# A change to a kernel

A Trainium2 kernel in raw Bass for eight cores. Each change is traced through the code before it is run; then its result is given, and at the end why.

## The inputs

From the reference program:

~~~python
kernel_name = 'mk_prb_d2_jaxref_r8_466ff4'
~~~

The reference program's inputs, by name, type and shape, before any split over the cores:

~~~text
L0_attn_u: float32 [2, 1024, 256]
L0_attn_W_in: float32 [256, 1288]
L0_attn_conv_w: float32 [768, 4]
L0_attn_conv_b: float32 [768]
L0_attn_dt_bias: float32 [8]
L0_attn_A_log: float32 [8]
L0_attn_D_param: float32 [8]
L0_attn_norm_w: float32 [512]
L0_attn_W_out: float32 [512, 256]
L0_ffn_w_gate_up: float32 [2048, 256]
L0_ffn_w_proj: float32 [256, 1024]
L1_attn_W_qkv: float32 [768, 256]
L1_attn_b_qkv: float32 [768]
L1_attn_W_out: float32 [256, 256]
L1_attn_b_out: float32 [256]
L1_ffn_weight: float32 [256, 256]
L1_ffn_bias: float32 [256]
L1_ffn_ln_gamma: float32 [256]
L1_ffn_ln_beta: float32 [256]
~~~

## The kernel

This version passes the check below. Parts that the changes do not touch are left out, as marked.

~~~python
from contextlib import ExitStack
import concourse.bass as bass
from concourse import mybir
F32 = mybir.dt.float32
BF16 = mybir.dt.bfloat16
F16 = mybir.dt.float16
ALU = mybir.AluOpType
ACT = mybir.ActivationFunctionType
AX = mybir.AxisListType
P = 128
B, L, D = 2, 1024, 256
NCORES = 8
KD = D // P
SPAN = 512
SPANS = L // SPAN
TT = SPAN // P
NT = L // P
DI, DS, NH, HD, TAPS = 512, 128, 8, 64, 4
CONV = DI + 2 * DS
NXC, NZ = CONV // P, DI // P
FH = 1024
NJ = FH // P
GROUP = 64
# ... lines 24 to 99 left out
QK_COLS = [2 * QS, SPAN, SPAN]
HSUM, YSUM = 2 * P, 2 * P + TT
FILLERS = [
# ... lines 103 to 109 stand in the diff
     ([("second", 0, 2), ("proj", 1, 1), ("proj", 1, 2)], [("proj", 1, 3)] + [("mix", 1, i) for i in range(TT)])],
]
FILLER_WORK = [
    [([], [("turn", 1, 0)]),
     ([("dt", 1, 0)], [("conv", 1, 0)]),
     ([("conv", 1, 1)], []),
     ([], [("proj", 0, 0)])],
    [([], []),
     ([], [("turnq", 0, 0)]),
# ... lines 119 to 125 stand in the diff
    + [("turnq", 1, 0), ("look", 0, 2), ("look", 0, 3), ("q", 1, 0)]
    + [("look", 0, 4), ("second", 1, 0), ("look", 0, 5), ("k", 1, 1)]
    + [("look", 0, 6), ("look", 0, 7), ("second", 1, 1), ("k", 1, 2)]
# ... lines 129 to 133 left out
def build(nc, u, W_in, conv_w, conv_b, dt_bias, A_log, D_param, norm_w, W_out0, w_gate_up, w_proj,
          W_qkv, b_qk, b_v, W_out1, b_out1, w_ffn, b_ffn, gamma, beta, own, unseen1, unseen2, out):
    with ExitStack() as ctx:
        def sb(name, shape, dt=F32):
            return ctx.enter_context(nc.sbuf_tensor(name, shape, dt))
        def sem(name):
            return ctx.enter_context(nc.semaphore(name))
# ... lines 141 to 143 left out
        wo0 = sb("wo0", [P, NZ, D])
        wqkvT = sb("wqkvT", [P, KD, 3 * D])
        xd_mem = sb("xd_mem", [P, NZ * SPAN])
# ... lines 147 to 158 left out
        mhalf = sb("mhalf", [P, NT])
        all_ones = sb("all_ones", [P, P])
        cw = sb("cw", [P, NXC, TAPS])
        cb = sb("cb", [P, NXC])
        nw = sb("nw", [P, NZ])
        dpar = sb("dpar", [P, NZ])
# ... lines 165 to 171 left out
        x = sb("x", [P, NT, D])
        xn = sb("xn", [P, TT, D])
# ... lines 174 to 180 left out
        zs_mem = sb("zs_mem", [P, NZ * SPAN])
        raw = [arena_a[:, m * NXC * (SPAN + 3):(m + 1) * NXC * (SPAN + 3)].rearrange(
            "p (i t) -> p i t", i=NXC) for m in range(2)]
        cv = arena_a[:, 2 * NXC * (SPAN + 3):].rearrange("p (i t) -> p i t", i=NXC)
        prob = [xs_mem[:, SPAN * n:SPAN * (n + 1)] for n in range(NPROB)]
        decay = [arena_b[:, 1024 * k:1024 * (k + 1)].rearrange("p (h l) -> p h l", h=NH) for k in range(2)]
        edec = [arena_b[:, 1024 * (2 + k):1024 * (3 + k)].rearrange("p (h l) -> p h l", h=NH) for k in range(2)]
        bca = [arena_b[:, 1024 * (4 + k):1024 * (5 + k)].rearrange("p (h l) -> p h l", h=NH) for k in range(2)]
        yf = arena_b[:, 6144:8192].rearrange("p (i t) -> p i t", i=NZ)
# ... lines 190 to 195 left out
        vext = arena_c[:, :].rearrange("p (t h c) -> p t h c", t=NT, h=AH)
        xs = xs_mem[:, :].rearrange("p (i t) -> p i t", i=NXC)
# ... lines 198 to 201 left out
        zs = zs_mem[:, :].rearrange("p (i t) -> p i t", i=NZ)
        xd = xd_mem[:, :].rearrange("p (i t) -> p i t", i=NZ)
# ... lines 204 to 212 left out
        btok, gm = arena_d[:, 0:128], arena_d[:, 128:256]
        xw, sdec = arena_d[:, 768:1280], arena_d[:, 1280:1792]
        state = arena_d[:, 1792:2816].rearrange("p (m e) -> p m e", m=2)
        yv = arena_d[:, 2816:3328].rearrange("p (i t) -> p i t", i=NZ)
        ysq = arena_d[:, 3328:3840].rearrange("p (i t) -> p i t", i=NZ)
# ... lines 218 to 227 left out
        dtv = h32[:, :, 0:P]
        dtok = sb("dtok", [P, TT, 2 * NH])
        stats = sb("stats", [P, NT, 6])
# ... lines 231 to 236 stand in the diff
        mm = ctx.enter_context(nc.psum_tensor("mm", [P, 4, 512], F32))
        bank_t = ctx.enter_context(nc.psum_tensor("bank_t", [P, 512], F32))
        bank_g = ctx.enter_context(nc.psum_tensor("bank_g", [P, 512], F32))
        bank_y = ctx.enter_context(nc.psum_tensor("bank_y", [P, 512], F32))
        bank_s = ctx.enter_context(nc.psum_tensor("bank_s", [P, 512], F32))
        acum_d = nc.dram_tensor("acum_d", [NT, NH * P], F32).ap()
# ... lines 243 to 246 left out
def setup_weights(nc, g):
    sem = g.sem
# ... lines 249 to 255 left out
    scale = [half_words(m) for m in (g.arena_b[:, 6144:7168], g.arena_b[:, 7168:8192], g.arena_a[:, 5138:6162])]
    quantised_to = [g.wguT[:, 0, :], g.wguT[:, 1, :], g.wpT[:, :, :].rearrange("p j d -> p (j d)")]
    sum_banks = [g.bank_t, g.bank_y, g.bank_s, g.bank_g]
# ... lines 259 to 280 left out
    def load(sp, x_loaded):
# ... lines 282 to 286 left out
        sp.dma_start(g.win[:, :, 0:2 * DI + 2 * DS + NH], g.W_in.rearrange("(k p) n -> p k n", p=P)).then_inc(ld_win, 16)
# ... lines 288 to 312 left out
    def constants(pool):
# ... lines 314 to 316 left out
        pool.memset(g.win[:, :, 2 * DI + 2 * DS + NH:], 0.0).then_inc(cleared, 1)
# ... lines 318 to 338 left out
    def to_bf16(act, p):
        act.wait_ge(ld_gu[p], 16)
        nc.scalar.copy(wb[p], stage[p]).then_inc(wb_ready[p], 1)
# ... lines 342 to 344 left out
    def first_root(pool):
        pool.wait_ge(first_var, 1)
        nc.gpsimd.tensor_tensor(g.rstd[:, 0:TT], g.veps[:, 0:TT], g.mhalf[:, 0:TT], ALU.pow).then_inc(first_rstd, 1)
    def signed_scale(dve, p):
        dve.wait_ge(guarded, p + 1)
        dve.wait_ge(sign_ready, p + 1)
        nc.vector.tensor_tensor(signed[p], signed[p], scale[p], ALU.mult).then_inc(sized, 1)
# ... lines 352 to 355 left out
    def sizes(act, p):
        act.wait_ge(ld_gu[p], 16)
        nc.scalar.activation(size[p], stage[p], ACT.Abs, scale=2.0).then_inc(size_ready, 1)
    def signs(act, p):
        nc.scalar.activation(signed[p], stage[p], ACT.Sign).then_inc(sign_ready, 1)
    def means(act, p):
        for n in range(4 * p, 4 * (p + 1)):
            act.wait_ge(sums_ready, n + 1)
            nc.scalar.activation(scale[p][:, 512 * (n % 4):512 * (n % 4 + 1)], sum_banks[n % 4][:, :], ACT.Copy,
                                 scale=0.5 / GROUP).then_inc(scale_ready, 1)
    def scaled_outputs(act):
        for i in range(NZ):
            nc.scalar.activation(g.wo0[:, i, :], g.wo0[:, i, :], ACT.Copy, scale=g.nw[:, i:i + 1]).then_inc(wo0_scaled, 1)
# ... lines 369 to 388 left out
    def banks_read(pe):
        pe.wait_ge(f_ready, 2)
        pe.wait_ge(bo_ready, 1)
        pe.wait_ge(wo0_scaled, NZ)
    def keep(dve, p):
        dve.wait_ge(scale_ready, 4 * (p + 1))
        nc.vector.tensor_scalar(scale[p], scale[p], 1e-8, None, ALU.max).then_inc(guarded, 1)
        dve.wait_ge(guarded, p + 1)
        nc.vector.tensor_tensor(size[p], size[p], scale[p], ALU.is_gt).then_inc(kept, 1)
    def straight_through(engine, ops, p):
        engine.wait_ge(kept, p + 1)
        engine.wait_ge(sized, p + 1)
        ops.tensor_tensor(signed[p], size[p], signed[p], ALU.mult).then_inc(joined, 1)
# ... lines 402 to 415 left out
    def rates(dve):
        dve.wait_ge(aexp_ready, 1)
        nc.vector.tensor_scalar(g.nega[:, :], aexp, -1.0, None, ALU.mult).then_inc(nega_ready, 1)
# ... lines 419 to 422 left out
    def ffn_weights(dve):
        dve.wait_ge(fsum_full, 1)
        nc.vector.tensor_scalar(fhalf, g.bank_s[:, 0:1], 0.5 / (D * D), 0.5e-5, ALU.mult, ALU.add).then_inc(f_ready, 1)
        nc.vector.tensor_scalar(fneg, g.bank_s[:, 0:1], -0.5 / (D * D), -0.5e-5, ALU.mult, ALU.add).then_inc(f_ready, 1)
# ... lines 427 to 436 left out
def layer_norm_stats(nc, dve, g, src, norm_no, s, ln_stat, ln_var):
    for i in range(TT):
        nc.vector.bn_stats(g.stats[:, TT * s + i, :], src[:, i, :]).then_inc(ln_stat, 1)
    for i in range(TT):
        dve.wait_ge(ln_stat, 2 * TT * norm_no + i + 1)
        nc.vector.bn_aggr(g.mv[:, TT * s + i, :], g.stats[:, TT * s + i, :]).then_inc(ln_stat, 1)
    dve.wait_ge(ln_stat, 2 * TT * (norm_no + 1))
    cols = slice(TT * s, TT * (s + 1))
    nc.vector.tensor_scalar(g.veps[:, cols], g.mv[:, cols, 1], 1e-5, None, ALU.add).then_inc(ln_var, 1)
def layer_norm_apply(nc, dve, g, src, norm_no, s, ln_rstd, xn_ready):
    dve.wait_ge(ln_rstd, norm_no + 1)
    for i in range(TT):
        t = TT * s + i
        nc.vector.tensor_scalar(g.xn[:, i, :], src[:, i, :], g.mv[:, t, 0:1], g.rstd[:, t:t + 1],
                                ALU.subtract, ALU.mult).then_inc(xn_ready, 1)
def one_sequence(nc, m):
    g = type("Mem", (), m)
    sem = g.sem
    x_loaded, x_out = [sem("x_loaded0"), sem("x_loaded1")], sem("x_out")
    setup = setup_weights(nc, g)
    ln_stat, ln_var, ln_rstd, xn_ready = sem("ln_stat"), sem("ln_var"), sem("ln_rstd"), sem("xn_ready")
# ... lines 458 to 464 left out
    conv_first, conv_tap, xs_ready, halo_ready = (
        sem("conv_first"), sem("conv_tap"), sem("xs_ready"), sem("halo_ready"))
    decay_rel, decay_ready, edec_ready, wend_diff, wend_exp = (
# ... lines 468 to 475 stand in the diff
    hsq_ready, hacc_ready = sem("hsq_ready"), sem("hacc_ready")
    ysq_ready, ysq2_ready, yacc_ready = sem("ysq_ready"), sem("ysq2_ready"), sem("yacc_ready")
# ... lines 478 to 493 left out
    order = [("turn", 0, k) for k in range(KD)] + [("dt", 0, 0)] + [("conv", 0, i) for i in range(NXC)]
    for span in range(SPANS):
        order += [("z", span, i) for i in range(NZ)]
# ... lines 497 to 502 left out
    ring = ["dve" if kind in ("up", "proj", "mix", "q", "k", "look") else "act" for kind, _, _ in order]
# ... lines 504 to 510 left out
    def filled(engine, tile):
        engine.wait_ge(mm_full, place[tile] + 1)
# ... lines 513 to 516 left out
        before = [n for n in range(place[tile]) if slot_of(n) == slot_of(place[tile])]
# ... lines 518 to 533 left out
    bank_t, bank_g, bank_y, bank_s, mm = g.bank_t, g.bank_g, g.bank_y, g.bank_s, g.mm
# ... lines 535 to 537 left out
    with nc.Block() as block:
        @block.sync
        def _(sp):
            setup.load(sp, x_loaded)
            for s in range(SPANS):
                sp.wait_ge(acum_ready, s + 1)
                for cc in range(TT):
                    sp.dma_start(g.acum_d[TT * s + cc, :].rearrange("(h t) -> h t", h=NH),
                                 g.dtv[VW * cc:VW * cc + NH, 1, :]).then_inc(acum_stored[cc], 16)
# ... lines 547 to 586 left out
            for s in range(SPANS):
                if s:
                    sp.wait_ge(yv_ready, NZ * NT)
# ... lines 590 to 592 left out
                if s == 0:
                    sp.wait_ge(xs_ready, NXC * SPANS)
# ... lines 595 to 611 left out
        def _(pool):
# ... lines 613 to 631 left out
            def norm_root(norm_no, s):
                inverse_root(norm_no + 1, slice(TT * s, TT * s + TT), g.veps, g.rstd, ln_var, ln_rstd)
            setup.constants(pool)
            setup.first_root(pool)
            norm_root(0, 1)
            setup.value_bias(pool)
            setup.small_products(pool)
# ... lines 639 to 644 stand in the diff
                for cc in range(TT):
                    c = TT * s + cc
                    if cc:
# ... lines 648 to 650 left out
                    if s:
                        heads = slice(HG * cc, HG * (cc + 1))
                        pool.wait_ge(xs_ready, NXC * SPANS)
# ... lines 654 to 663 left out
            filled(pool, ("proj", SPANS - 1, TT - 1))
# ... lines 665 to 671 left out
            def last_root(part):
                tiles = LAST_TILES[part]
                inverse_root(3 + part, slice(TT + tiles.start, TT + tiles.stop), g.veps, g.rstd, ln_var, ln_rstd)
# ... lines 675 to 688 left out
            pool.wait_ge(y_full, NT)
            for f in range(TT):
                if f == 0:
                    pool.wait_ge(ln_rstd, 2 + len(LAST_TILES))
# ... lines 693 to 699 left out
        def _(act):
            def decay_exponents(c, heads):
                cc, s = c % TT, c // TT
                act.wait_ge(bca_loaded[c % 2], 16 * (c // 2 + 1))
                act.wait_ge(dtok_ready, s + 1)
                if c >= 2:
                    act.wait_ge(y_full, c - 1)
                for h in heads:
                    nc.scalar.activation(g.decay[c % 2][:, h, :], g.bca[c % 2][:, h, :], ACT.Relu, scale=-1.0,
                                         bias=g.dtok[:, cc, h:h + 1]).then_inc(decay_rel, 1)
            def decay_to_end(c):
                act.wait_ge(wend_diff, c + 1)
                if c:
                    act.wait_ge(xw_ready, c)
# ... lines 714 to 717 left out
            def decay_between(c):
                act.wait_ge(decay_rel, NH * (c + 1))
                nc.scalar.activation(g.decay[c % 2], g.decay[c % 2], ACT.Exp, scale=-1.0).then_inc(decay_ready, 1)
            def decay_from_start(c):
                act.wait_ge(bca_loaded[c % 2], 16 * (c // 2 + 1))
                if c >= 2:
                    act.wait_ge(y_full, c - 1)
                nc.scalar.activation(g.edec[c % 2], g.bca[c % 2], ACT.Exp).then_inc(edec_ready, 1)
            def take_first_high():
                act.wait_ge(xnT_ready, KD)
                for k in range(KD):
                    nc.scalar.copy(g.xhi[:, k, :], bank_of(("turn", 0, k))).then_inc(act_read, 1)
            def take_turned(s, k):
                tile = ("turn", s, k)
# ... lines 732 to 735 left out
                nc.scalar.copy(g.xnT[:, k, :], bank_of(tile)).then_inc(xnT_ready, 1)
                if k == KD - 1:
                    for kk in range(KD):
                        nc.scalar.copy(g.xhi[:, kk, :], bank_of(("turn", s, kk))).then_inc(act_read, 1)
            def take_dt(s):
# ... lines 741 to 745 left out
                nc.scalar.activation(g.dtv[:, 1, :], bank_of(tile)[:, 0:P], ACT.Abs, bias=g.dtb[:, 0:1]).then_inc(dt_act, 1)
                nc.scalar.activation(g.dtv[:, 0, :], bank_of(tile)[:, 0:P], ACT.Relu, bias=g.dtb[:, 0:1]).then_inc(act_read, 1)
                act.wait_ge(dt_act, 3 * s + 1)
                nc.scalar.activation(g.dtv[:, 1, :], g.dtv[:, 1, :], ACT.Exp, scale=-1.0).then_inc(dt_act, 1)
                act.wait_ge(dt_act, 3 * s + 2)
                nc.scalar.activation(g.dtv[:, 1, :], g.dtv[:, 1, :], ACT.Ln, bias=1.0).then_inc(dt_act, 1)
            def take_conv(s, i):
                tile = ("conv", s, i)
                filled(act, tile)
                if s:
                    act.wait_ge(xs_ready, NXC * s)
                nc.scalar.copy(g.raw[s % 2][:, i, 3:3 + SPAN], bank_of(tile)).then_inc(conv_first, 1)
                nc.scalar.activation(g.cv[:, i, :], bank_of(tile), ACT.Identity, bias=g.cb[:, i:i + 1],
                                     scale=g.cw[:, i, 3:4]).then_inc(act_read, 1)
            def take_turned1(s, k):
                tile = ("turn1", s, k)
                filled(act, tile)
                if k == 0:
                    filled(act, ("up", SPANS - 1, NJ - 1))
                    act.wait_ge(xs_ready, NXC * SPANS)
                nc.scalar.copy(xn_of(g, s)[:, k, :], bank_of(tile)).then_inc(act_read, 1)
            def take_own(s, _):
# ... lines 768 to 770 left out
                nc.scalar.copy(g.xqT[:, s, :, :], bank).then_inc(xqT_ready, 1)
                for kk in range(KD):
                    last = nc.scalar.activation(g.xgf[:, s, kk, :], bank[:, kk, :], ACT.Identity, bias=g.bet[:, kk:kk + 1],
                                                scale=g.gam[:, kk:kk + 1])
# ... lines 775 to 779 left out
                nc.scalar.copy(g.xghi[:, s, :, :], g.xgf[:, s, :, :]).then_inc(xghi_ready, 1)
            def take_values(t):
                act.wait_ge(v_const, 2)
                act.wait_ge(v_full, t + 1)
                nc.scalar.copy(g.vext[:, t, :, 0:AD], (bank_g, bank_y)[t % 2][:, 0:D].rearrange(
                    "p (h d) -> p h d", d=AD)).then_inc(v_read, 1)
            def second_part(s, idx):
# ... lines 787 to 789 left out
                nc.scalar.copy(qkp(g, idx, 1)[:, 0:n], g.hsq[:, qn % 2, 0:n]).then_inc(q2_ready, 1)
            def take_qk(s, idx):
                tile, qn, n = ("k" if idx else "q", s, idx), 3 * s + idx, QK_COLS[idx]
                filled(act, tile)
                if s:
                    act.wait_ge(qk_stored[idx], 16 * (3 if idx else 6) * s)
                if idx == 0:
                    for f in range(2):
                        last = nc.scalar.activation(qkp(g, idx, 0)[:, QS * f:QS * (f + 1)], bank_of(tile)[:, QS * f:QS * (f + 1)],
                                                    ACT.Identity, bias=g.bqk[:, f:f + 1])
                else:
                    last = nc.scalar.activation(qkp(g, idx, 0), bank_of(tile), ACT.Identity, bias=g.bqk[:, 1 + idx:2 + idx])
                last.then_inc(q1_ready, 1)
            take = {"turn": take_turned, "dt": lambda s, _: take_dt(s), "conv": take_conv,
# ... lines 804 to 823 left out
            setup.means(act, 2)
            take_conv(0, 4)
            setup.signs(act, 2)
# ... lines 827 to 837 stand in the diff
                        act.wait_ge(yf_ready, TT * s)
# ... lines 839 to 850 stand in the diff
                        act.wait_ge(yv_ready, NZ * TT * s)
                    else:
                        act.wait_ge(setup.bv_full, 1)
                    nc.scalar.activation(g.xd[:, i, :], g.xs[:, i, :], ACT.Copy, scale=g.dpar[:, i:i + 1]).then_inc(xd_ready, 1)
                def high_part(j):
                    hn = NJ * s + j
                    h_made(act, hn)
                    if s and j == 0:
                        filled(act, ("proj", s - 1, TT - 1))
                    nc.scalar.copy(g.hhi[:, j, :], g.h32[:, hn % 3, :]).then_inc(hhi_ready, 1)
# ... lines 861 to 872 left out
                for j in range(NJ):
                    hn = NJ * s + j
                    filled(act, ("gate", s, j))
                    if hn >= 2:
                        h_made(act, hn - 2)
                    nc.scalar.activation(g.hsil[:, hn % 2, :], bank_of(("gate", s, j)), ACT.Silu).then_inc(act_read, 1)
# ... lines 879 to 889 stand in the diff
                    act.wait_ge(yf_ready, c + 1)
                    if c:
                        act.wait_ge(ysq2_ready, c)
                    nc.scalar.activation(g.ysq[:, :, :], g.yf[:, :, P * (c % TT):P * (c % TT + 1)], ACT.Square).then_inc(ysq_ready, 1)
                for cc in range(TT):
                    if s == 0:
                        fill_in(FILLERS[s][cc][0])
                    if cc + 1 < TT:
                        decay_to_end(TT * s + cc + 1)
# ... lines 899 to 904 stand in the diff
                    fill_in(FILLERS[s][cc][1])
                    if s and cc == 0:
                        for i in range(NZ):
# ... lines 908 to 917 left out
            def exponentials(n):
# ... lines 919 to 923 left out
                nc.scalar.activation(g.prob[n % NPROB][:, 0:width], score_banks[n % 3][:, 0:width], ACT.Exp,
                                     scale=1.0 / 4.0).then_inc(exp_done, 1)
            def take_sums(c):
# ... lines 927 to 929 left out
                nc.scalar.copy(g.osb[:, c % 2, :], bank_s[:, QS * (c % TT):QS * (c % TT + 1)]).then_inc(osb_ready, 1)
# ... lines 931 to 938 left out
        def _(dve):
            def layer_norm(norm_no, s, src):
                layer_norm_stats(nc, dve, g, src, norm_no, s, ln_stat, ln_var)
                layer_norm_apply(nc, dve, g, src, norm_no, s, ln_rstd, xn_ready)
            def span_of_x(s):
                return g.x[:, TT * s:TT * (s + 1), :]
            wide_h = [P, NH, HD]
            def low_turned(s):
                for k in range(KD):
                    evacuated(dve, ("turn", s, k))
                    nc.vector.tensor_tensor(g.xlo[:, k, :], g.xnT[:, k, :], g.xhi[:, k, :], ALU.subtract).then_inc(xlo_ready, 1)
            def step_sizes(s):
# ... lines 951 to 954 left out
                nc.vector.tensor_scalar(g.dtv[:, 0, :], g.dtv[:, 2, :], g.nega[:, 0:1], None, ALU.mult).then_inc(dt_ready, 1)
                dve.wait_ge(dt_ready, 2 * s + 2)
                nc.vector.tensor_tensor_scan(g.dtv[:, 1, :], g.all_ones[:, :], g.dtv[:, 0, :], 0.0, ALU.mult, ALU.add).then_inc(acum_ready, 1)
            def convolve(s, i):
                cn = NXC * s + i
                evacuated(dve, ("conv", s, i))
                dve.wait_ge(conv_first, cn + 1)
                if i == 0 and s:
                    nc.vector.tensor_copy(g.raw[1][:, :, 0:3], g.raw[0][:, :, SPAN:SPAN + 3]).then_inc(halo_ready, 1)
                    dve.wait_ge(halo_ready, s)
                for w in range(TAPS - 1):
                    if w:
                        dve.wait_ge(conv_tap, 3 * cn + w)
                    nc.vector.scalar_tensor_tensor(
                        out=g.cv[:, i, :], in0=g.raw[s % 2][:, i, w:w + SPAN], scalar=g.cw[:, i, w:w + 1],
                        in1=g.cv[:, i, :], op0=ALU.mult, op1=ALU.add).then_inc(conv_tap, 1)
            def convolve_pair(first):
# ... lines 972 to 975 left out
                for w in range(TAPS - 1):
                    for m, i in enumerate(pair):
                        if w:
                            dve.wait_ge(conv_tap, 3 * first + 2 * (w - 1) + m + 1)
                        nc.vector.scalar_tensor_tensor(
                            out=g.cv[:, i, :], in0=g.raw[0][:, i, w:w + SPAN], scalar=g.cw[:, i, w:w + 1],
                            in1=g.cv[:, i, :], op0=ALU.mult, op1=ALU.add).then_inc(conv_tap, 1)
# ... lines 983 to 988 left out
            def add_projected(s, i):
                t, tile = TT * s + i, ("proj", s, i)
# ... lines 991 to 993 left out
                nc.vector.scalar_tensor_tensor(out=g.x[:, t, :], in0=bank_of(tile)[:, 0:D], scalar=g.rss[:, TT + i:TT + i + 1],
                                               in1=g.x[:, t, :], op0=ALU.mult, op1=ALU.add).then_inc(dve_read, 1)
            def add_mixed(s, i):
# ... lines 997 to 1000 left out
                nc.vector.scalar_tensor_tensor(out=g.x[:, t, :], in0=bank_of(tile)[:, 0:D], scalar=g.rss[:, i:i + 1],
                                               in1=g.x[:, t, :], op0=ALU.mult, op1=ALU.add).then_inc(dve_read, 1)
            def gate_output(c):
                s, cc = divmod(c, TT)
                dve.wait_ge(y_full, c + 1)
                if c:
                    dve.wait_ge(yf_ready, c)
                dve.wait_ge(xd_ready, NZ * (s + 1))
                nc.vector.tensor_tensor(g.yv[:, :, :], bank_y[:, :].rearrange("p (i t) -> p i t", i=NZ),
                                        g.xd[:, :, P * cc:P * (cc + 1)], ALU.add).then_inc(yv_ready, NZ)
                dve.wait_ge(yv_ready, NZ * (c + 1))
                if s and cc == 0:
                    filled(dve, ("mix", s - 1, TT - 1))
                nc.vector.tensor_tensor(g.yf[:, :, P * cc:P * (cc + 1)], g.yv[:, :, :],
                                        g.zs[:, :, P * cc:P * (cc + 1)], ALU.mult).then_inc(yf_ready, 1)
            def decay_state(c):
                dve.wait_ge(over_chunk, c + 1)
                if c:
                    dve.wait_ge(state_ready, c)
                    nc.vector.tensor_tensor(g.sdec[:, :].rearrange("p (h e) -> p h e", h=NH),
                                            g.state[:, (c - 1) % 2, :].rearrange("p (h e) -> p h e", h=NH),
                                            g.wend[:, 2, :].unsqueeze(2).broadcast_to(wide_h), ALU.mult).then_inc(sdec_ready, 1)
# ... lines 1023 to 1050 left out
            def maximum(part, h):
                tile = ("look", part, h)
                filled(dve, tile)
# ... lines 1054 to 1060 left out
            def split_max(n):
# ... lines 1062 to 1067 left out
                nc.vector.tensor_scalar(m0, top, -1.0, None, ALU.mult).then_inc(m_split, 1)
                dve.wait_ge(m_split, 4 * n + 1)
                nc.vector.scalar_tensor_tensor(out=rest, in0=top, scalar=-1.0, in1=m0, op0=ALU.mult,
# ... lines 1071 to 1078 left out
            def take_max(n):
                rows = MROWS * len(batch(n)[1])
                bank_t_full(dve, "max", n)
# ... lines 1082 to 1091 stand in the diff
                dve.wait_ge(yf_ready, c + 1)
                dve.wait_ge(ysq2_ready, c)
                dve.wait_ge(yacc_ready, c)
                nc.vector.tensor_tensor(g.ysq[:, :, :], yc, yc, ALU.mult).then_inc(ysq_ready, 1)
# ... lines 1096 to 1099 left out
            def mean_square(i):
                tile = ("mix", 1, i)
                filled(dve, tile)
                if i == 0:
                    evacuated(dve, ("mix", 0, TT - 1))
                nc.vector.tensor_scalar(g.vss[:, i:i + 1], bank_of(tile)[:, D:D + 1], 1.0 / DI, 1e-5, ALU.mult,
                                        ALU.add).then_inc(yss_var, 1)
            def late_stats(part):
                tiles, base = LAST_TILES[part], 4 * TT + 2 * LAST_TILES[part].start
                for i in tiles:
                    evacuated(dve, ("mix", 1, i))
                    nc.vector.bn_stats(g.stats[:, TT + i, :], g.x[:, TT + i, :]).then_inc(ln_stat, 1)
                for n, i in enumerate(tiles):
                    dve.wait_ge(ln_stat, base + n + 1)
                    nc.vector.bn_aggr(g.mv[:, TT + i, :], g.stats[:, TT + i, :]).then_inc(ln_stat, 1)
                cols = slice(TT + tiles.start, TT + tiles.stop)
                dve.wait_ge(ln_stat, base + 2 * len(tiles))
                nc.vector.tensor_scalar(g.veps[:, cols], g.mv[:, cols, 1], 1e-5, None, ALU.add).then_inc(ln_var, 1)
            def late_apply(part):
                dve.wait_ge(ln_rstd, 3 + part)
                filled(dve, ("turnq", 0, 0))
                for i in LAST_TILES[part]:
                    t = TT + i
                    nc.vector.tensor_scalar(g.xn[:, i, :], g.x[:, t, :], g.mv[:, t, 0:1], g.rstd[:, t:t + 1],
                                            ALU.subtract, ALU.mult).then_inc(xn_ready, 1)
            work = {"turn": lambda s, _: low_turned(s), "dt": lambda s, _: step_sizes(s), "conv": convolve,
                    "turnq": lambda s, _: low_own(s), "k": split_qk, "q": split_qk,
                    "third": lambda s, i: third_part(3 * s + i), "look": maximum, "split": split_first,
                    "max": lambda _, n: take_max(n), "proj": add_projected}
            def by_token(s):
                dve.wait_ge(dtok_turned, s + 1)
                if s:
                    dve.wait_ge(decay_rel, NH * TT * s)
                turned = bank_g[:, 0:2 * P].rearrange("p (a c r) -> p a c r", a=2, c=TT)
                nc.vector.tensor_copy(g.dtok[:, :, :].rearrange("p c (a h) -> p a c h", a=2),
                                      turned[:, :, :, 0:NH]).then_inc(dtok_ready, 1)
                dve.wait_ge(dtok_ready, s + 1)
                end_decay(TT * s)
            def take_first_turned():
                for k in range(KD):
                    filled(dve, ("turn", 0, k))
                    nc.vector.tensor_copy(g.xnT[:, k, :], bank_of(("turn", 0, k))).then_inc(xnT_ready, 1)
            setup.first_norm_stats(dve, x_loaded)
            dve.wait_ge(x_loaded[1], 16)
            layer_norm_stats(nc, dve, g, span_of_x(1), 0, 1, ln_stat, ln_var)
# ... lines 1145 to 1147 left out
            layer_norm_apply(nc, dve, g, span_of_x(1), 0, 1, ln_rstd, xn_ready)
# ... lines 1149 to 1164 left out
            setup.signed_scale(dve, 2)
            setup.straight_through(dve, nc.vector, 2)
            setup.out_bias(dve)
# ... lines 1168 to 1174 stand in the diff
                    nc.vector.tensor_tensor(g.hlo[:, j, :], g.h32[:, hn % 3, :], g.hhi[:, j, :], ALU.subtract).then_inc(hlo_ready, 1)
                def add_square(j):
                    dve.wait_ge(hsq_ready, (NJ - 1) * s + j)
                    dve.wait_ge(hacc_ready, NJ * s + j)
                    nc.vector.tensor_tensor(g.hacc[:, :], g.hacc[:, :], g.hsq[:, j % 2, :], ALU.add).then_inc(hacc_ready, 1)
                def steps_times_x(c):
                    cc = c % TT
                    dve.wait_ge(x_turned, c + 1)
                    if c >= 2:
                        dve.wait_ge(y_full, c - 1)
                    nc.vector.tensor_tensor(g.xdt[c % 2].rearrange("p (h e) -> p h e", h=NH),
                                            bank_t[:, :].rearrange("p (h e) -> p h e", h=NH),
                                            g.dtok[:, cc, NH:2 * NH].unsqueeze(2).broadcast_to(wide_h), ALU.mult).then_inc(xdt_ready, 1)
                def state_rows(c):
                    dve.wait_ge(wend_exp, c + 1)
                    dve.wait_ge(xdt_ready, c + 1)
                    if c:
                        dve.wait_ge(s_full, c)
                    nc.vector.tensor_tensor(g.xw[:, :].rearrange("p (h e) -> p h e", h=NH),
                                            g.xdt[c % 2].rearrange("p (h e) -> p h e", h=NH),
# ... lines 1195 to 1201 stand in the diff
                    cc = c % TT
                    dve.wait_ge(xs_ready, NXC * (c // TT + 1))
# ... lines 1204 to 1214 stand in the diff
                    evacuated(dve, ("gate", s, j))
                    filled(dve, ("up", s, j))
                    if j == 0:
# ... lines 1218 to 1224 left out
                            dve.wait_ge(hacc_ready, hn - 2)
                        dve.wait_ge(hhi_ready, hn - 2)
                        dve.wait_ge(hlo_ready, hn - 2)
# ... lines 1228 to 1240 stand in the diff
                    if j == NJ - 1:
                        end_decay(TT * s + 1)
                        mask_and_decay(TT * s)
                for cc in range(TT):
# ... lines 1245 to 1256 left out
                    dve.wait_ge(s_full, c + 1)
                    dve.wait_ge(sdec_ready, c + 1)
                    if c >= 2:
                        dve.wait_ge(y_full, c - 1)
                    nc.vector.tensor_tensor(g.state[:, c % 2, :], g.sdec[:, :], bank_s[:, :], ALU.add).then_inc(state_ready, 1)
                    if cc + 1 < TT:
# ... lines 1263 to 1269 stand in the diff
                                                    ALU.mult, ALU.add).then_inc(hss_var, 1)
                        if cc + 2 < TT:
                            end_decay(c + 2)
# ... lines 1273 to 1275 left out
                if s == 0:
                    by_token(1)
                    for kind, span, i in SPAN_END_WORK:
# ... lines 1279 to 1287 stand in the diff
            for i in range(2):
                mean_square(i)
            for i in range(2):
# ... lines 1291 to 1308 left out
            def normalise(c):
                T, gr = divmod(c, GROUPS)
                bank_t_full(dve, "spread", c)
                nc.vector.tensor_tensor(g.onT[:, gr, QS * T:QS * (T + 1)], g.osb[:, c % 2, :], bank_t[:, P:P + QS],
                                        ALU.mult).then_inc(bt_read, 1)
# ... lines 1314 to 1339 left out
        def _(pe):
            def turn(out, src):
                rows = src.shape[0]
                return nc.tensor.transpose(out, src, g.identf[0:rows, 0:rows])
            def turn_tokens(tile, norm_no):
                k = tile[2]
                ring_free(pe, tile)
                for i in range(TT):
                    if norm_no is None:
                        pe.wait_ge(setup.first_xn, i + 1)
                    else:
                        pe.wait_ge(xn_ready, TT * norm_no + i + 1)
# ... lines 1352 to 1378 left out
                tile, cols = ("proj", s, i), slice(P * i, P * (i + 1))
# ... lines 1380 to 1402 left out
            def turn_own(s, _):
                tile = ("turnq", s, 0)
                ring_free(pe, tile)
                for i in range(TT):
                    for k in range(KD):
                        at = QS * k + QB * i
                        last = nc.tensor.matmul(bank_of(tile)[:, at:at + QB], g.xn[:, i, P * k:P * (k + 1)], g.sel[:, :],
                                                start=True, stop=True)
                last.then_inc(mm_full, 1)
            def mix(s, i):
                tile = ("mix", s, i)
                ring_free(pe, tile)
                pe.wait_ge(yf_ready, TT * s + (i + 1 if s else TT))
                for i2 in range(NZ):
                    last = nc.tensor.matmul(bank_of(tile)[:, 0:D], g.yf[:, i2, P * i:P * (i + 1)], g.wo0[:, i2, :],
                                            start=(i2 == 0), stop=(i2 == NZ - 1))
# ... lines 1419 to 1428 left out
                nc.tensor.matmul(bank_of(tile), g.qst[T][0:KROWS, h, :], g.kst[s][0:KROWS, h, :],
                                 start=True, stop=True).then_inc(mm_full, 1)
# ... lines 1431 to 1437 stand in the diff
                for k in range(KD):
                    last = nc.tensor.matmul((bank_g, bank_y)[t % 2][:, 0:D],
# ... lines 1440 to 1448 left out
            fill = {"turn": lambda s, k: turn_tokens(("turn", s, k), 0),
                    "turn1": lambda s, k: turn_tokens(("turn1", s, k), 1 + s),
                    "dt": project_steps,
                    "conv": lambda s, i: project(("conv", s, i), DI + P * i, P),
                    "turnq": turn_own, "k": project_qk, "q": project_qk, "look": scores_for_max,
                    "proj": project_hidden, "mix": mix,
                    "v": lambda _, t: value_tile(t), "max": lambda _, n: turn_max(n)}
            def sum_partitions(acc, at, done):
                for i in range(TT):
                    last = nc.tensor.matmul(bank_g[:, at + i:at + i + 1], acc[:, P * i:P * (i + 1)],
# ... lines 1459 to 1461 left out
            for k in range(KD):
                turn_tokens(("turn", 0, k), None)
            setup.group_sums(pe, 0)
            pe.wait_ge(setup.ld_win, 16)
            project_steps(0, 0)
# ... lines 1467 to 1473 stand in the diff
                    last = turn(bank_g[:, P * a:P * (a + 1)], g.dtv[:, row, :])
                last.then_inc(dtok_turned, 1)
            def turn_chunk(c):
                s, cc = divmod(c, TT)
                cols = slice(P * cc, P * (cc + 1))
                pe.wait_ge(xs_ready, NXC * (s + 1))
                if c:
                    pe.wait_ge(xdt_ready, c)
                for i in range(NZ):
                    last = turn(bank_t[:, P * i:P * (i + 1)], g.xs[:, i, cols])
# ... lines 1484 to 1490 stand in the diff
                    pe.wait_ge(hacc_ready, NJ * (s + 1))
                    sum_partitions(g.hacc, HSUM, hss_full)
                if cc == 3:
                    pe.wait_ge(hss_var, s + 1)
                turn(bank_g[:, 0:P], g.xs[:, NZ, cols])
                nc.tensor.matmul(bank_g[:, P:2 * P], g.xs[:, NZ, cols], g.xs[:, NZ + 1, cols],
                                 start=True, stop=True).then_inc(bg_ready, 1)
            for i in range(NXC):
# ... lines 1499 to 1502 left out
                project(("conv", 0, i), DI + P * i, P)
                if i == 4:
                    turn_steps(0)
            for s in range(SPANS):
                for i in range(NZ):
# ... lines 1508 to 1510 left out
                pe.wait_ge(xlo_ready, KD * (s + 1))
                if s == 0:
# ... lines 1513 to 1521 stand in the diff
                    c, cols = TT * s + cc, slice(P * cc, P * (cc + 1))
                    for kind, span, i in FILLERS[s][cc][0]:
# ... lines 1524 to 1530 stand in the diff
                    if cc + 1 < TT:
                        turn_chunk(c + 1)
# ... lines 1533 to 1536 left out
                    pe.wait_ge(m_ready, c + 1)
                    if c:
                        pe.wait_ge(cdec_ready, c)
                        pe.wait_ge(yv_ready, NZ * c)
                    for h in range(NH):
# ... lines 1542 to 1548 left out
                    last.then_inc(y_full, 1)
# ... lines 1550 to 1576 left out
            def scores_less_max(n):
# ... lines 1578 to 1581 left out
                if n == 0:
                    pe.wait_ge(v_read, NT)
# ... lines 1584 to 1726 left out
~~~

## The check

Each version is built for the chip and then run in the instruction-level simulator with its race detector on. The run must end, and the outputs must be finite and agree with the reference within bounds. A version can fail by a data race, a semaphore race, a deadlock, NaN or inf, wrong values, a read of memory that it has not written, or a refusal by the build. The simulator fills memory that was never written with NaN and refuses most reads of bytes that still belong to an earlier tile.

## Change 1, to the kernel above

~~~diff
--- before.py
+++ after.py
@@ -103,7 +103,7 @@
     [([("turn", 1, 0), ("turn", 1, 1)], [("dt", 1, 0), ("conv", 1, 0)]),
      ([("conv", 1, 1), ("conv", 1, 2)], [("conv", 1, 3)]),
      ([("conv", 1, 4), ("conv", 1, 5)], [("proj", 0, 0)]),
-     ([("proj", 0, 1), ("proj", 0, 2)], [("proj", 0, 3)])],
+     ([("proj", 0, 1), ("proj", 0, 2), ("proj", 0, 3)], [])],
     [([], [("turn1", 0, 0), ("turn1", 0, 1), ("turnq", 0, 0)]),
      ([], [("q", 0, 0), ("k", 0, 1)]),
      ([("second", 0, 0), ("k", 0, 2)], [("second", 0, 1), ("proj", 1, 0)]),
@@ -119,7 +119,7 @@
      ([("q", 0, 0), ("k", 0, 1)], [("third", 0, 0), ("k", 0, 2)]),
      ([("third", 0, 1), ("third", 0, 2), ("proj", 1, 0)], [("proj", 1, 1), ("proj", 1, 2)])],
 ]
-SPAN_END_WORK = [("proj", 0, 1), ("proj", 0, 2), ("proj", 0, 3), ("conv", 1, 2), ("conv", 1, 3)]
+SPAN_END_WORK = [("proj", 0, 1), ("proj", 0, 2), ("proj", 0, 3), ("conv", 1, 2)]
 LAST_TILES = [range(0, 2), range(2, 3), range(3, TT)]
 AFTER_NORM = (
     [("look", 0, 0), ("look", 0, 1)] + [("turn1", 1, k) for k in range(KD)]
@@ -231,6 +231,7 @@
         mv = sb("mv", [P, NT, 2])
         veps = sb("veps", [P, NT])
         rstd = sb("rstd", [P, NT])
+        shift = sb("shift", [P, TT])
         vss = sb("vss", [P, 2 * TT])
         rss = sb("rss", [P, 2 * TT])
         wend = sb("wend", [P, 3, NH])
@@ -468,8 +469,9 @@
         sem("decay_rel"), sem("decay_ready"), sem("edec_ready"), sem("wend_diff"), sem("wend_exp"))
     cdec_ready, over_chunk = sem("cdec_ready"), sem("over_chunk")
     x_turned, bg_ready, s_full, y_full = sem("x_turned"), sem("bg_ready"), sem("s_full"), sem("y_full")
-    xdt_ready, bg_read, xw_ready, m_ready = (
-        sem("xdt_ready"), sem("bg_read"), sem("xw_ready"), sem("m_ready"))
+    xdt_ready, bg_read, btok_ready, xw_ready, m_ready = (
+        sem("xdt_ready"), sem("bg_read"), sem("btok_ready"), sem("xw_ready"), sem("m_ready"))
+    ln_shift = sem("ln_shift")
     xd_ready, wo1_loaded = sem("xd_ready"), sem("wo1_loaded")
     sdec_ready, state_ready, yv_ready, yf_ready = sem("sdec_ready"), sem("state_ready"), sem("yv_ready"), sem("yf_ready")
     hhi_ready, hlo_ready = sem("hhi_ready"), sem("hlo_ready")
@@ -639,6 +641,9 @@
             for s in range(SPANS):
                 if s:
                     norm_root(1, 0)
+                    pool.wait_ge(ln_rstd, 2)
+                    nc.gpsimd.scalar_tensor_tensor(out=g.shift[:, :], in0=g.mv[:, 0:TT, 0], scalar=-1.0, in1=g.rstd[:, 0:TT],
+                                                   op0=ALU.mult, op1=ALU.mult).then_inc(ln_shift, 1)
                 for j in range(NJ):
                     if j and j % 2 == 0:
                         add_even_square(s, j)
@@ -827,11 +832,32 @@
             take_conv(0, 5)
             setup.to_bf16(act, 2)
             setup.small_loaded(act)
+            def take_xs(s, i):
+                act.wait_ge(conv_tap, 3 * (NXC * s + i + 1) + (2 if s == 0 and i % 2 == 0 else 0))
+                if s:
+                    act.wait_ge(yf_ready, TT * s)
+                    act.wait_ge(y_full, TT * s)
+                nc.scalar.activation(g.xs[:, i, :], g.cv[:, i, :], ACT.Silu).then_inc(xs_ready, 1)
+            def keys_of_state(c):
+                act.wait_ge(bg_ready, c + 1)
+                if c:
+                    act.wait_ge(s_full, c)
+                nc.scalar.copy(g.btok[:, :], bank_g[:, 0:P]).then_inc(btok_ready, 1)
+            def normalise_first():
+                filled(act, ("turn", 1, KD - 1))
+                act.wait_ge(ln_shift, 1)
+                for i in range(TT):
+                    nc.scalar.activation(g.xn[:, i, :], g.x[:, i, :], ACT.Identity, bias=g.shift[:, i:i + 1],
+                                         scale=g.rstd[:, i:i + 1]).then_inc(xn_ready, 1)
             for s in range(SPANS):
                 decay_exponents(TT * s, range(NH))
                 decay_to_end(TT * s)
                 decay_from_start(TT * s)
                 decay_between(TT * s)
+                if s:
+                    decay_exponents(TT * s + 1, range(NH))
+                    for i in range(NZ):
+                        take_xs(s, i)
                 for i in range(NZ):
                     filled(act, ("z", s, i))
                     if s:
@@ -839,12 +865,6 @@
                     nc.scalar.activation(g.zs[:, i, :], bank_of(("z", s, i)), ACT.Silu).then_inc(act_read, 1)
                 if s == 0:
                     setup.scaled_outputs(act)
-                def take_xs(i):
-                    act.wait_ge(conv_tap, 3 * (NXC * s + i + 1) + (2 if s == 0 and i % 2 == 0 else 0))
-                    if s:
-                        act.wait_ge(yf_ready, TT * s)
-                        act.wait_ge(y_full, TT * s)
-                    nc.scalar.activation(g.xs[:, i, :], g.cv[:, i, :], ACT.Silu).then_inc(xs_ready, 1)
                 def skip_part(i):
                     act.wait_ge(xs_ready, NXC * s + i + 1)
                     if s:
@@ -879,11 +899,16 @@
                     if j:
                         high_part(j - 1)
                         square(j - 1)
-                    for i in range(2 * j, min(2 * j + 2, NXC)):
-                        take_xs(i)
+                    for i in (range(2 * j, min(2 * j + 2, NXC)) if s == 0 else range(NZ, NXC) if j == 0 else []):
+                        take_xs(s, i)
                     if s == 0 and j >= NZ:
                         skip_part(j - NZ)
-                    decay_exponents(TT * s + 1, [j])
+                    if s == 0:
+                        decay_exponents(TT * s + 1, [j])
+                    if s and j == 2:
+                        normalise_first()
+                    if j == NJ - 2 - s:
+                        keys_of_state(TT * s)
                 high_part(NJ - 1)
                 square(NJ - 1)
                 def output_squares(c):
@@ -899,6 +924,7 @@
                         decay_from_start(TT * s + cc + 1)
                         if cc:
                             decay_exponents(TT * s + cc + 1, range(NH))
+                        keys_of_state(TT * s + cc + 1)
                         decay_between(TT * s + cc + 1)
                     if s:
                         fill_in(FILLERS[s][cc][0])
@@ -1082,10 +1108,9 @@
                 if n >= 2:
                     dve.wait_ge(m_loaded[n - 2], 16)
                 nc.vector.tensor_copy(g.nm[0:rows, n % 2, :], bank_t[:, :].bitcast(BF16)[0:rows, 0:P]).then_inc(bt_read, 1)
-            def layer_norm1():
+            def layer_norm1_stats():
                 evacuated(dve, ("mix", 0, TT - 1))
-                filled(dve, ("turn", 1, KD - 1))
-                layer_norm(1, 0, span_of_x(0))
+                layer_norm_stats(nc, dve, g, span_of_x(0), 1, 0, ln_stat, ln_var)
             def last_squares():
                 c = NT - 1
                 yc = g.yf[:, :, P * (TT - 1):]
@@ -1168,7 +1193,7 @@
             setup.ffn_weights(dve)
             for s in range(SPANS):
                 if s:
-                    layer_norm1()
+                    layer_norm1_stats()
                 def low_part(j):
                     hn = NJ * s + j
                     dve.wait_ge(hhi_ready, hn + 1)
@@ -1195,7 +1220,7 @@
                                             g.wend[:, 1, :].unsqueeze(2).broadcast_to(wide_h), ALU.mult).then_inc(xw_ready, 1)
                 def mask_and_decay(c):
                     dve.wait_ge(decay_ready, c + 1)
-                    dve.wait_ge(bg_read, 2 * (c + 1))
+                    dve.wait_ge(bg_read, c + 1)
                     nc.vector.tensor_tensor(g.decay[c % 2], g.decay[c % 2],
                                             g.gm[:, :].unsqueeze(1).broadcast_to([P, NH, P]), ALU.mult).then_inc(m_ready, 1)
                 def decay_rows(c):
@@ -1204,11 +1229,10 @@
                     dve.wait_ge(edec_ready, c + 1)
                     cT = g.xs[:, NXC - 1, P * cc:P * (cc + 1)].unsqueeze(1).broadcast_to([P, NH, P])
                     nc.vector.tensor_tensor(g.edec[c % 2], g.edec[c % 2], cT, ALU.mult).then_inc(cdec_ready, 1)
-                def keys_of_state(c):
+                def masked_keys(c):
                     dve.wait_ge(bg_ready, c + 1)
                     if c:
                         dve.wait_ge(m_ready, c)
-                    nc.vector.tensor_copy(g.btok[:, :], bank_g[:, 0:P]).then_inc(bg_read, 1)
                     nc.vector.tensor_tensor(g.gm[:, :], bank_g[:, P:2 * P], g.upper[:, :], ALU.mult).then_inc(bg_read, 1)
                 for j in range(NJ):
                     hn = NJ * s + j
@@ -1228,13 +1252,13 @@
                     nc.vector.tensor_tensor(g.h32[:, hn % 3, :], g.hsil[:, hn % 2, :], bank_of(("up", s, j)), ALU.mult).then_inc(dve_read, 1)
                     if j:
                         low_part(j - 1)
-                    if j == NJ - 4:
+                    if j == NJ - 4 - s:
                         steps_times_x(TT * s)
-                    if j == NJ - 3:
+                    if j == NJ - 3 - s:
                         state_rows(TT * s)
-                    if j == NJ - 2:
-                        keys_of_state(TT * s)
-                    if s and j == 4:
+                    if j == NJ - 2 - s:
+                        masked_keys(TT * s)
+                    if s and j == NJ - 2:
                         decay_rows(TT)
                     if j and j % 2 == 0:
                         add_square(j - 1)
@@ -1263,7 +1287,7 @@
                         decay_state(c + 1)
                         steps_times_x(c + 1)
                         state_rows(c + 1)
-                        keys_of_state(c + 1)
+                        masked_keys(c + 1)
                         if cc + 1 == 2:
                             dve.wait_ge(hss_full, s + 1)
                             nc.vector.tensor_scalar(g.vss[:, TT:2 * TT], bank_g[:, HSUM:HSUM + TT], 1.0 / FH, 1.1920929e-07,
@@ -1279,9 +1303,10 @@
                         work[kind](span, i)
                     dve.wait_ge(yss_full, 1)
                     nc.vector.tensor_scalar(g.vss[:, 0:TT], bank_g[:, YSUM:YSUM + TT], 1.0 / DI, 1e-5, ALU.mult, ALU.add).then_inc(yss_var, 1)
-                    convolve(1, 4)
+                    convolve(1, 3)
                     for i in range(TT):
                         add_mixed(0, i)
+                    convolve(1, 4)
                     convolve(1, 5)
             last_squares()
             add_projected(1, TT - 1)
@@ -1431,7 +1456,8 @@
             def value_tile(t):
                 if t == 0:
                     pe.wait_ge(hss_var, SPANS)
-                    pe.wait_ge(bg_read, 2 * NT)
+                    pe.wait_ge(bg_read, NT)
+                    pe.wait_ge(btok_ready, NT)
                     pe.wait_ge(yv_ready, NZ * NT)
                 if t >= 2:
                     pe.wait_ge(v_read, t - 1)
@@ -1467,7 +1493,8 @@
             def turn_steps(s):
                 pe.wait_ge(acum_ready, s + 1)
                 if s:
-                    pe.wait_ge(bg_read, 2 * TT * s)
+                    pe.wait_ge(bg_read, TT * s)
+                    pe.wait_ge(btok_ready, TT * s)
                 else:
                     pe.wait_ge(setup.scale_ready, 4 * setup.pieces)
                 for a, row in enumerate((1, 2)):
@@ -1484,7 +1511,8 @@
                 last.then_inc(x_turned, 1)
                 pe.wait_ge(dtok_ready, s + 1)
                 if c:
-                    pe.wait_ge(bg_read, 2 * c)
+                    pe.wait_ge(bg_read, c)
+                    pe.wait_ge(btok_ready, c)
                 if c == TT:
                     pe.wait_ge(yss_var, 1)
                 if cc == 2:
@@ -1513,9 +1541,9 @@
                     for k in range(KD):
                         pe.wait_ge(setup.quantised[k], 1)
                 for j in range(NJ):
-                    if j == NJ // 2:
-                        if s == 0:
-                            setup.banks_read(pe)
+                    if s == 0 and j == NJ // 2:
+                        setup.banks_read(pe)
+                    if j == (2 if s else NJ // 2):
                         turn_chunk(TT * s)
                     swiglu(s, j)
                 for cc in range(TT):
@@ -1524,7 +1552,7 @@
                         if kind in fill:
                             fill[kind](span, i)
                     pe.wait_ge(xw_ready, c + 1)
-                    pe.wait_ge(bg_read, 2 * c + 1)
+                    pe.wait_ge(btok_ready, c + 1)
                     if c:
                         pe.wait_ge(state_ready, c)
                     nc.tensor.matmul(bank_s[:, :], g.btok[:, :], g.xw[:, :], start=True, stop=True).then_inc(s_full, 1)
~~~

### Trace

1. The hunks, in order.
- FILLERS: `("proj", 0, 3)` moves to the first list of span 0, cc 3 (ring of `mm`).
- SPAN_END_WORK: loses `("conv", 1, 3)`.
- New SBUF `shift` [P, 4]; new semaphores `btok_ready`, `ln_shift`.
- Pool: computes `shift`, increments `ln_shift`.
- ACT: `take_xs(s, i)`, `keys_of_state`, `normalise_first`; span 1 takes chunk 5's exponents and xs 0..3 before z.
- ACT: `keys_of_state` also runs in the chunk loop.
- DVE: only statistics for norm 1; `masked_keys` writes `gm`; `bg_read` counts once per chunk.
- DVE: span 1 steps run one j earlier, `decay_rows(TT)` at j 6; `convolve(1,3)` and `convolve(1,4)` are placed around the mixes.
- PE: waits on `bg_read` and `btok_ready`; `turn_chunk(4)` moves to j 2.

2. `bg_read` recount. One increment per chunk, eight in all. The printed waits are `mask_and_decay` c+1, `turn_chunk` c, `turn_steps(1)` 4 and `value_tile` NT=8. Formerly 2c+1 meant btok of chunk c written; now `btok_ready` c+1 says it. Every printed reader is converted.

3. btok. ACT writes after `bg_ready` c+1 and `s_full` c, so the matmul of chunk c-1 has finished reading. PE reads after `btok_ready` c+1. The next transpose into bank_g waits for both readers: `bg_read` c and `btok_ready` c. That closes PE against ACT and PE against DVE. At c=4, `turn_steps(1)` waits 4 and 4 before it writes bank_g.

4. Can ACT and DVE read bank_g together? ACT copies `bank_g[:, 0:P]`, DVE reads `bank_g[:, P:2 * P]`; both wait for `bg_ready` c+1 and no line orders them. The Trainium skill's PSUM page counts two engines reading one bank and quadrant at once as a collision. The columns are disjoint and neither writes. Data races need a write; whether the check flags read against read is not shown. This stays a possible B.

5. gm. `masked_keys(c)` waits `m_ready` c, so the mask of chunk c-1 has finished reading. `mask_and_decay(c)` waits `bg_read` c+1. Closed.

6. shift. Pool runs `norm_root(1, 0)`, then waits `ln_rstd` 2. The earlier increment came from `norm_root(0, 1)`, so 2 means this root is done. mv columns 0..3 were written by DVE before `ln_var`, which the root waited on. Operands are all SBUF, in0 is [P,4] strided, and the scalar is an immediate. -mean·rstd as bias with rstd as scale gives (x-mean)·rstd. Value correct.

7. xn. ACT writes after `filled(act, ("turn", 1, KD - 1))`, meaning PE has read span 1's norm 0. `ln_shift` 1 carries the DVE statistics, which follow `evacuated(dve, ("mix", 0, TT - 1))`, so x is final. `xn_ready` stood at 4 from DVE; the turn tiles waited for it, so ACT's four follow it. PE's turn1 waits 5..8. `late_apply` waits for turnq(0,0), after these reads.

8. xs early. `take_xs(1, 0)` waits `conv_tap` 21, (1,3) waits 30, (1,4) 33, (1,5) 36. DVE order stays conv 2, 3, 4, 5, so counts match. `yf_ready` 4 and `y_full` 4 cover span 0's readers. For (1,3), DVE must get past `yss_full`; its PE lines are left out. (1,4) and (1,5) are taken at j 0 after the silu of gate(1,0). DVE reaches them after add_mixed, which needs PE's mixes and not the z or gate reads, except through the unprinted ring order.

9. Chunk 5's exponents. `bca_loaded[1]` 48 and `y_full` 4. `decay_between(4)` waits `decay_rel` 40 and is issued before them. `decay_between(5)` waits 48. The sp load lines are left out.

10. turn_chunk(4) at j 2. It needs `xs_ready` 12, from ACT j 0, whose gate(1,0) is already issued. `xdt_ready` 4, `dtok_ready` 2 and `yss_var` 1 are earlier. DVE `steps_times_x(4)` is at j 3, `state_rows(4)` at j 4, `masked_keys(4)` at j 5; ACT keys at j 5. PE issues the transposes before swiglu 2, so none closes a cycle. Span 0: PE at j 4, ACT and DVE at j 6.

11. Chunk loop. ACT `keys_of_state(c+1)` waits for PE's `turn_chunk(c+1)`, which follows PE's first fillers. Span 1, cc 2: PE fills k(0,2) before the state matmul, while ACT's own first fillers come after the keys. q(0,0) and k(0,1) were taken by ACT in cc 1, and DVE's q and k work is in its first list for cc 2, so k(0,2) does not need the later ACT work. `turn_chunk(7)` needs `xdt_ready` 7, `bg_read` 7, `btok_ready` 7 and `hss_var` 2, all made in the DVE's and ACT's previous trip. At cc 3 there are no keys. Span 0 runs ACT's first fillers before the keys, so conv(1,4) and conv(1,5) are drained.

12. proj(0,3) now precedes `s_full` 4. Its slot must be free by then. DVE reads proj(0,1), (0,2) and (0,3) only in SPAN_END_WORK, after `dve.wait_ge(s_full, c + 1)` at c=3. If `slot_of` gave DVE tiles only two banks, proj(0,3) would need proj(0,1) read, and the PE would block before the matmul that DVE awaits: a deadlock. If all four banks rotate over one order, its slot was conv(1,5)'s, read by ACT in cc 2, and nothing blocks. With three DVE banks it would need proj(0,0), in DVE's cc 3 second list. The `slot_of` definition is left out, so this cannot be decided.

13. last_squares and the span 1 tail keep their order. `decay_rows(TT)` at j 6 needs `xs_ready` 12 and `edec_ready` 5, both earlier, and y(4) comes later on PE.

14. Weighing. The printed waits close all write hazards and the semaphore counts agree. The open risks are the unprinted ring slot of proj(0,3) (D) and the unordered pair of reads of bank_g (B). The riskiest new access is ACT's rewrite of btok, closed by `act.wait_ge(s_full, c)`. Forecast: the version is expected to pass, with moderate confidence.

Verdict before the run: it passes the check (chance of passing: 62 in 100).

### Result

The version was refused by the build.

~~~text
ValueError: I-285: Engine Pool is invalid for TensorScalarPtr instruction. Must be DVE. A scalar_tensor_tensor runs only on the Vector engine (DVE), and the compiler refuses the program. Use nc.vector.scalar_tensor_tensor
  line 1744, in kernel: build(nc, out=out, **args)
  line 247, in build: one_sequence(nc, body)
  line 613, in one_sequence: @block.gpsimd
  line 645, in _: nc.gpsimd.scalar_tensor_tensor(out=g.shift[:, :], in0=g.mv[:, 0:TT, 0], scalar=-1.0, in1=g.rstd[:, 0:TT],
~~~

## Trying a fix

The build refuses the Pool instruction that change 1 added in the span loop: `nc.gpsimd.scalar_tensor_tensor(out=g.shift[:, :], ...)`. The message (I-285) says that this form exists on the DVE alone, and names TensorScalarPtr as the instruction it becomes. Step 6 checked its waits and value but not its engine. No other printed line gives this form to Pool. A repair has to supply `-mean * rstd` through forms that each engine takes. The DVE already holds the final means in `layer_norm1_stats`, so it can negate them with a `tensor_scalar` without waiting for the root. Pool then multiplies by `rstd` with `tensor_tensor`, which it already runs in `first_root`. Moving the whole product to the DVE would make that queue wait for `ln_rstd` again, which the change removed. `ln_shift` then counts two steps.

~~~diff
--- before.py
+++ after.py
@@ -643,6 +643,6 @@
                     norm_root(1, 0)
                     pool.wait_ge(ln_rstd, 2)
-                    nc.gpsimd.scalar_tensor_tensor(out=g.shift[:, :], in0=g.mv[:, 0:TT, 0], scalar=-1.0, in1=g.rstd[:, 0:TT],
-                                                   op0=ALU.mult, op1=ALU.mult).then_inc(ln_shift, 1)
+                    pool.wait_ge(ln_shift, 1)
+                    nc.gpsimd.tensor_tensor(g.shift[:, :], g.shift[:, :], g.rstd[:, 0:TT], ALU.mult).then_inc(ln_shift, 1)
                 for j in range(NJ):
                     if j and j % 2 == 0:
@@ -846,5 +846,5 @@
             def normalise_first():
                 filled(act, ("turn", 1, KD - 1))
-                act.wait_ge(ln_shift, 1)
+                act.wait_ge(ln_shift, 2)
                 for i in range(TT):
                     nc.scalar.activation(g.xn[:, i, :], g.x[:, i, :], ACT.Identity, bias=g.shift[:, i:i + 1],
@@ -1112,4 +1112,5 @@
                 evacuated(dve, ("mix", 0, TT - 1))
                 layer_norm_stats(nc, dve, g, span_of_x(0), 1, 0, ln_stat, ln_var)
+                nc.vector.tensor_scalar(g.shift[:, :], g.mv[:, 0:TT, 0], -1.0, None, ALU.mult).then_inc(ln_shift, 1)
             def last_squares():
                 c = NT - 1
~~~

The DVE negates after its wait on all of `ln_stat`, Pool multiplies after `ln_shift` 1 and `ln_rstd` 2, and ACT reads after `ln_shift` 2, so both increments are ordered and no cycle arises. No memory is added. The refusal hid the rest of change 1: the ring slot of `("proj", 0, 3)`, the order of left-out PE work and the paired reads of `bank_g` remain untested. A pass is likely, with those as the doubt. Chance of passing: 77 in 100.

The patched version failed with a data race.

~~~text
PsumBankConflict: PSUM bank conflict (core 0): DVE READ(bank_g) and the earlier Activation READ(bank_g) both use PSUM bank 5, partitions 0-31, and nothing orders them: the earlier instruction is Activation instruction #94 and engine DVE is only synchronized with Activation instructions through #90. Two engines may not access one 2048-byte PSUM bank within the same 32-partition quadrant at the same time, reads included and whether or not their bytes overlap (here partitions 0-127 on Activation and 0-127 on DVE): the bank is one single-ported RAM per partition and the hardware does not arbitrate. On trn2 the NEFF runs to completion and NRT reports TRAINIUM_NC_ERROR_TYPE_PSUM_COLLISION (NRT_EXEC_COMPLETED_WITH_ERR, code 1004), a colliding read can return corrupted data and a colliding Activation or DVE write is mostly dropped; measured for every pairing of a PE write, an Activation read or write and a DVE read or write in one block, clean across quadrants and across banks. Order the two with a semaphore wait, or put them on different banks. (neuron-cc's scheduler fences such pairs, in a
~~~

### A second try, on top of the first

The refusal of the first try is gone, and a fault that it hid now shows. It is the one that step 4 left open. The Activation engine reads `bank_g[:, 0:P]` in `keys_of_state` and the DVE reads `bank_g[:, P:2 * P]` in `masked_keys`, both after `bg_ready` c + 1 alone. Before change 1 both reads stood on the DVE queue. The message, cut at its end, counts read against read on one bank and quadrant, and finds the DVE synchronized through Activation #90 against a read at #94. `gm` was ordered; the bank was not. A repair can put one read behind the other. The DVE waiting for `btok_ready` c + 1 suits, since the Activation read never needs that chunk's `gm`. The one printed function serves span starts and chunk trips.

~~~diff
--- before.py
+++ after.py
@@ -1233,4 +1233,5 @@
                 def masked_keys(c):
                     dve.wait_ge(bg_ready, c + 1)
+                    dve.wait_ge(btok_ready, c + 1)
                     if c:
                         dve.wait_ge(m_ready, c)
~~~

The DVE read now follows the Activation copy of the same chunk, and the next copy follows `bg_ready`, for which the PE first waits on `bg_read`. The sums in `bank_g` are read after `masked_keys` and guarded by `hss_var` or `yss_var`. The new risk is a cycle: before its copy, the Activation queue needs `wend_diff`, `xw_ready` and `y_full` from earlier DVE work, so none is seen in printed lines. Left-out fillers and ring slots keep some doubt. Chance of passing: 83 in 100.

The patched version passed the check.

The run confirms that both faults are gone; the patched version was not run on a chip. The patch cures them and gives up the overlap of the two `bank_g` reads; the DVE's read now also waits for the work queued before the Activation copy. "The refusal of the first try" is false: the build refused change 1, not the first try. "after `bg_ready` c + 1 alone" is false: `s_full` c and `m_ready` c are also awaited, though neither orders that pair. `y_full` is not DVE work: the PE increments it. The DVE's `bg_ready` wait is now implied.

## Why change 1 failed

The instruction kind, not its operands, decides the refusal: a `scalar_tensor_tensor` is a Vector engine instruction, even with an immediate scalar. That rule comes from the message.

The second rule is the one that step 4 took from the Trainium skill's PSUM page: two engines may not use one bank and quadrant at once, even for two reads of disjoint columns. Queue order on the DVE protected these reads until the change put one of them on ACT.

On a chip. The build refuses this version, so no program exists and nothing reaches a chip.

The trace in hindsight. Step 6 missed the refusal. It checked the order through `ln_rstd` 2, the memory ("Operands are all SBUF"), the shapes and the arithmetic, then closed with "Value correct". Whether Pool may execute a `scalar_tensor_tensor` at all was taken for granted.

The printed code gave a warning, though no proof: each other printed `scalar_tensor_tensor` is issued as `nc.vector.scalar_tensor_tensor`, while `first_root` gives Pool a `nc.gpsimd.tensor_tensor`. The new line was the only printed one to pair the first kind with Pool.

Step 4 found the second fault, cited the page rightly, and left open only whether the check flags read against read. Its sentence "Data races need a write" is false for a PSUM bank. The first try's run shows that the check does flag two reads, so step 14 should not have set this against a pass as a mere risk. Step 12's doubt about `("proj", 0, 3)` ended well: the patched version keeps that move and passed, so its ring slot blocks nothing there.

To carry over. When a change adds a compute instruction on Pool, check that this instruction kind is allowed on that engine, apart from its operands: a `scalar_tensor_tensor` must be on the Vector engine even with an immediate scalar. When a change moves one of two reads of one PSUM bank and 32-partition quadrant to another engine, check that a semaphore wait, direct or through other waits, still orders the two, or put them on different banks: the queue order that kept them apart is gone.
